# Softmax normalisation of the second attention moved from TensorE transposes to VectorE 32×32 block transposes

A Trainium2 kernel in raw Bass, reviewed for correctness before it was run.

## The reference

~~~python
import numpy as np
import jax
import jax.numpy as jnp
def _softmax(x, axis=-1):
    return jax.nn.softmax(x, axis=axis)
def _gelu(x):
    return jax.nn.gelu(x, approximate=True)
def _silu(x):
    return jax.nn.silu(x)
def _sigmoid(x):
    return jax.nn.sigmoid(x)
def _layernorm(x, axis=-1, eps=1e-05):
    m = jnp.mean(x, axis=axis, keepdims=True)
    v = jnp.var(x, axis=axis, keepdims=True)
    return (x - m) / jnp.sqrt(v + eps)
def _scatter_add(tgt, idx, src, axis=0):
    return tgt.at[idx].add(src)
def _segment_sum(src, seg, n):
    return jax.ops.segment_sum(src, seg, n)
kernel_name = 'mk_hybrid_d1_jaxref_r4_74d2f4'
def setup_inputs(seed: int=0):
    np.random.seed(seed)
    _w = jnp.asarray
    def _L0_attn_a_setup():
        import jax, jax.numpy as jnp
        import numpy as np
        import math
        INPUT_WIDTH = 256
        KEY_WIDTH = 64
        VALUE_WIDTH = 64
        NUM_HEADS = 16
        key = jax.random.key(seed)
        k_x, k_q, k_k, k_v, k_p = jax.random.split(key, 5)
        n, s = (2, 512)
        scale = 1.0 / math.sqrt(INPUT_WIDTH)
        X = jax.random.normal(k_x, (n, s, INPUT_WIDTH), dtype=jnp.float32)
        Wq = jax.random.uniform(k_q, (INPUT_WIDTH, NUM_HEADS * KEY_WIDTH), jnp.float32, -scale, scale)
        Wk = jax.random.uniform(k_k, (INPUT_WIDTH, NUM_HEADS * KEY_WIDTH), jnp.float32, -scale, scale)
        Wv = jax.random.uniform(k_v, (INPUT_WIDTH, NUM_HEADS * VALUE_WIDTH), jnp.float32, -scale, scale)
        p_scale = 1.0 / math.sqrt(NUM_HEADS * VALUE_WIDTH)
        Wpost = jax.random.uniform(k_p, (NUM_HEADS * VALUE_WIDTH, INPUT_WIDTH), jnp.float32, -p_scale, p_scale)
        return {'X': X, 'Wq': Wq, 'Wk': Wk, 'Wv': Wv, 'Wpost': Wpost}
    _L0_attn_a_in = _L0_attn_a_setup()
    def _L0_attn_b_setup():
        import jax, jax.numpy as jnp
        import numpy as np
        NUM_HEADS = 16
        EMBED_DIM = 256
        HEAD_DIM = EMBED_DIM // NUM_HEADS
        ROPE_BASE = 10000.0
        def _split_heads(x):
            B, T, _ = x.shape
            return x.reshape(B, T, NUM_HEADS, HEAD_DIM).transpose(0, 2, 1, 3)
        def _rope(q, k):
            T = q.shape[-2]
            half = HEAD_DIM // 2
            dtype = q.dtype
            pos = jnp.arange(T, dtype=dtype)[:, None]
            idx = jnp.arange(half, dtype=dtype)[None, :]
            inv_freq = 1.0 / ROPE_BASE ** (idx / jnp.asarray(half, dtype))
            angles = pos * inv_freq
            sin = jnp.sin(angles)[None, None]
            cos = jnp.cos(angles)[None, None]
            def rot(x):
                x1, x2 = jnp.split(x, 2, axis=-1)
                return jnp.concatenate([x1 * cos - x2 * sin, x1 * sin + x2 * cos], axis=-1)
            return (rot(q), rot(k))
        key = jax.random.key(seed)
        ks = jax.random.split(key, 5)
        B, T, D = (2, 512, EMBED_DIM)
        s = 1.0 / np.sqrt(D)
        return {'x': jax.random.normal(ks[0], (B, T, D), jnp.float32), 'wq_w': jax.random.normal(ks[1], (D, D), jnp.float32) * s, 'wq_b': jnp.zeros((D,), jnp.float32), 'wk_w': jax.random.normal(ks[2], (D, D), jnp.float32) * s, 'wk_b': jnp.zeros((D,), jnp.float32), 'wv_w': jax.random.normal(ks[3], (D, D), jnp.float32) * s, 'wv_b': jnp.zeros((D,), jnp.float32), 'wo_w': jax.random.normal(ks[4], (D, D), jnp.float32) * s, 'wo_b': jnp.zeros((D,), jnp.float32)}
    _L0_attn_b_in = _L0_attn_b_setup()
    def _L0_ffn_setup():
        import jax, jax.numpy as jnp
        import numpy as np
        EPS = 1e-05
        def _quantize(W):
            gamma = jnp.mean(jnp.abs(W))
            return jnp.clip(jnp.round(W / (gamma + EPS)), -1.0, 1.0)
        key = jax.random.key(seed)
        k_x, k_w1, k_b1, k_w2, k_b2 = jax.random.split(key, 5)
        n_embd = 256
        d_ff = 4 * n_embd
        B, S = (4, 1024)
        bound1 = 1.0 / np.sqrt(n_embd)
        bound2 = 1.0 / np.sqrt(d_ff)
        x = jax.random.normal(k_x, (B, S, n_embd), dtype=jnp.float32)
        W1 = jax.random.uniform(k_w1, (d_ff, n_embd), jnp.float32, -bound1, bound1)
        b1 = jax.random.uniform(k_b1, (d_ff,), jnp.float32, -bound1, bound1)
        W2 = jax.random.uniform(k_w2, (n_embd, d_ff), jnp.float32, -bound2, bound2)
        b2 = jax.random.uniform(k_b2, (n_embd,), jnp.float32, -bound2, bound2)
        return {'x': x, 'W1': W1, 'b1': b1, 'W2': W2, 'b2': b2}
    _L0_ffn_in = _L0_ffn_setup()
    _d = {'L0_attn_a_X': _L0_attn_a_in['X'], 'L0_attn_a_Wq': _L0_attn_a_in['Wq'], 'L0_attn_a_Wk': _L0_attn_a_in['Wk'], 'L0_attn_a_Wv': _L0_attn_a_in['Wv'], 'L0_attn_a_Wpost': _L0_attn_a_in['Wpost'], 'L0_attn_b_wq_w': _L0_attn_b_in['wq_w'], 'L0_attn_b_wq_b': _L0_attn_b_in['wq_b'], 'L0_attn_b_wk_w': _L0_attn_b_in['wk_w'], 'L0_attn_b_wk_b': _L0_attn_b_in['wk_b'], 'L0_attn_b_wv_w': _L0_attn_b_in['wv_w'], 'L0_attn_b_wv_b': _L0_attn_b_in['wv_b'], 'L0_attn_b_wo_w': _L0_attn_b_in['wo_w'], 'L0_attn_b_wo_b': _L0_attn_b_in['wo_b'], 'L0_ffn_W1': _L0_ffn_in['W1'], 'L0_ffn_b1': _L0_ffn_in['b1'], 'L0_ffn_W2': _L0_ffn_in['W2'], 'L0_ffn_b2': _L0_ffn_in['b2']}
    _x0 = _d['L0_attn_a_X']
    _d['L0_attn_a_X'] = jax.random.normal(jax.random.fold_in(jax.random.key(seed), 1), (16, 512, 256), dtype=_x0.dtype)
    del _x0
    return _d
def reference(L0_attn_a_X, L0_attn_a_Wq, L0_attn_a_Wk, L0_attn_a_Wv, L0_attn_a_Wpost, L0_attn_b_wq_w, L0_attn_b_wq_b, L0_attn_b_wk_w, L0_attn_b_wk_b, L0_attn_b_wv_w, L0_attn_b_wv_b, L0_attn_b_wo_w, L0_attn_b_wo_b, L0_ffn_W1, L0_ffn_b1, L0_ffn_W2, L0_ffn_b2):
    def _L0_attn_a_ref(X, Wq, Wk, Wv, Wpost):
        import jax, jax.numpy as jnp
        import numpy as np
        import math
        INPUT_WIDTH = 256
        KEY_WIDTH = 64
        VALUE_WIDTH = 64
        NUM_HEADS = 16
        n, s, _ = X.shape
        Q = (X @ Wq).reshape(n, s, NUM_HEADS, KEY_WIDTH)
        K = (X @ Wk).reshape(n, s, NUM_HEADS, KEY_WIDTH)
        V = (X @ Wv).reshape(n, s, NUM_HEADS, VALUE_WIDTH)
        inv_sqrt_d = 1.0 / math.sqrt(KEY_WIDTH)
        raw_attn = jnp.einsum('bshe,bthe->bsth', Q, K * inv_sqrt_d)
        attn = jax.nn.softmax(raw_attn, axis=2)
        A = jnp.einsum('bsth,bthe->bshe', attn, V).reshape(n, s, NUM_HEADS * VALUE_WIDTH)
        A = jax.nn.gelu(A, approximate=False)
        P = A @ Wpost
        return X + P
    def _L0_attn_b_ref(x, wq_w, wq_b, wk_w, wk_b, wv_w, wv_b, wo_w, wo_b):
        import jax, jax.numpy as jnp
        import numpy as np
        NUM_HEADS = 16
        EMBED_DIM = 256
        HEAD_DIM = EMBED_DIM // NUM_HEADS
        ROPE_BASE = 10000.0
        def _split_heads(x):
            B, T, _ = x.shape
            return x.reshape(B, T, NUM_HEADS, HEAD_DIM).transpose(0, 2, 1, 3)
        def _rope(q, k):
            T = q.shape[-2]
            half = HEAD_DIM // 2
            dtype = q.dtype
            pos = jnp.arange(T, dtype=dtype)[:, None]
            idx = jnp.arange(half, dtype=dtype)[None, :]
            inv_freq = 1.0 / ROPE_BASE ** (idx / jnp.asarray(half, dtype))
            angles = pos * inv_freq
            sin = jnp.sin(angles)[None, None]
            cos = jnp.cos(angles)[None, None]
            def rot(x):
                x1, x2 = jnp.split(x, 2, axis=-1)
                return jnp.concatenate([x1 * cos - x2 * sin, x1 * sin + x2 * cos], axis=-1)
            return (rot(q), rot(k))
        B, T, D = x.shape
        q = _split_heads(x @ wq_w + wq_b)
        k = _split_heads(x @ wk_w + wk_b)
        v = _split_heads(x @ wv_w + wv_b)
        q, k = _rope(q, k)
        scale = HEAD_DIM ** (-0.5)
        logits = jnp.einsum('bhqd,bhkd->bhqk', q, k) * scale
        attn = jax.nn.softmax(logits, axis=-1)
        y = jnp.einsum('bhqk,bhkd->bhqd', attn, v)
        y = y.transpose(0, 2, 1, 3).reshape(B, T, D)
        return y @ wo_w + wo_b
    def _L0_ffn_ref(x, W1, b1, W2, b2):
        import jax, jax.numpy as jnp
        import numpy as np
        EPS = 1e-05
        def _quantize(W):
            gamma = jnp.mean(jnp.abs(W))
            return jnp.clip(jnp.round(W / (gamma + EPS)), -1.0, 1.0)
        Wq1 = _quantize(W1)
        Wq2 = _quantize(W2)
        h = jax.nn.relu(jnp.einsum('bsd,fd->bsf', x, Wq1) + b1)
        out = jnp.einsum('bsf,df->bsd', h, Wq2) + b2
        return out
    x = L0_attn_a_X
    x = x + _L0_attn_a_ref(_layernorm(x, axis=-1), L0_attn_a_Wq, L0_attn_a_Wk, L0_attn_a_Wv, L0_attn_a_Wpost)
    x = x + _L0_ffn_ref(_layernorm(x, axis=-1), L0_ffn_W1, L0_ffn_b1, L0_ffn_W2, L0_ffn_b2)
    x = x + _L0_attn_b_ref(_layernorm(x, axis=-1), L0_attn_b_wq_w, L0_attn_b_wq_b, L0_attn_b_wk_w, L0_attn_b_wk_b, L0_attn_b_wv_w, L0_attn_b_wv_b, L0_attn_b_wo_w, L0_attn_b_wo_b)
    x = x + _L0_ffn_ref(_layernorm(x, axis=-1), L0_ffn_W1, L0_ffn_b1, L0_ffn_W2, L0_ffn_b2)
    return x
_drawn_inputs = setup_inputs
def setup_inputs(seed=0):
    import zlib
    import numpy as np
    out = dict(_drawn_inputs(seed))
    spreads = {'L0_attn_b_wq_b': (0.0, 0.8),
     'L0_attn_b_wk_b': (0.0, 0.8),
     'L0_attn_b_wv_b': (0.0, 2.0),
     'L0_attn_b_wo_b': (0.0, 2.0)}
    factors = {'L0_attn_a_Wq': 8.0,
     'L0_attn_a_Wk': 8.0,
     'L0_attn_a_Wv': 8.0,
     'L0_attn_a_Wpost': 8.0,
     'L0_attn_b_wq_w': 8.0,
     'L0_attn_b_wk_w': 8.0,
     'L0_attn_b_wv_w': 8.0,
     'L0_attn_b_wo_w': 8.0,
     'L0_ffn_b1': 8.0,
     'L0_ffn_b2': 200.0}
    for name, (base, spread) in spreads.items():
        noise = np.random.default_rng([zlib.crc32(name.encode()), seed]).standard_normal(out[name].shape)
        drawn = base * np.exp(spread * noise) if base else spread * noise
        out[name] = jnp.asarray(drawn.astype(out[name].dtype))
    for name, factor in factors.items():
        out[name] = (out[name] * factor).astype(out[name].dtype)
    return out
~~~

## The kernel before

This version passed the check below.

Parts that the change does not touch are left out, as marked.

~~~python
import concourse.bass as bass
from concourse import mybir
from contextlib import ExitStack
def hybrid_block_kernel(nc, X, WQ, WK, WV, WPOST, WB, BQK, BV, WO, BO, W1T, B1, W2T, B2, COS, SIN, X1, OUT):
    F32, F32R = mybir.dt.float32, mybir.dt.float32r
    ALU = mybir.AluOpType
    ACT = mybir.ActivationFunctionType
    AX = mybir.AxisListType
    P = 128
    BATCH, S, D = X.shape
    TB = S // P
    KT = D // P
    DA = WQ.shape[1]
    H = 16
    HA = DA // H
    HB = D // H
    PAIRS = H // 2
    FF = W1T.shape[1]
    FT = FF // P
    QUADS = H // 4
    EPS = 1e-5
    SCALE_A = float(HA) ** -0.5
    SCALE_B = float(HB) ** -0.5
    UNITS = 2 * H
    HS = S // 2
    KB = 1024
    ctx = ExitStack()
    with ctx:
        arena = ctx.enter_context(nc.sbuf_tensor("arena", [P, 206 * KB // 4], F32))
        ARENA = nc.lookup_mloc(arena).addr
# ... lines 31 to 87 left out
        roped_q = at("roped_q", 102, [P, 2, 2, S], F32R)
        roped_k = at("roped_k", 110, [P, 3, 2, S], F32R)
        et = at("et", 50, [P, 5, 2, S])
        heads_b = at("heads_b", 194, [P, QUADS, S])
        weighted = at("weighted", 82, [P, 2, S])
        h32 = at("h32", 186, [P, 4, S])
        m_rows = at("m_rows", 202, [P, 2, 2, P], F32R)
        h_hi = at("h_hi", 154, [P, FT, S], F32R)
        h_lo = at("h_lo", 170, [P, FT, S], F32R)
        qk_flat = (at("q_flat", 154, [P, 2, S]), at("k_flat", 158, [P, 2, S]))
        rot = (at("q_rot", 162, [P, 4, S]), at("k_rot", 170, [P, 4, S]))
        max_b = at("max_b", 1.375, [P, 2, 2, TB])
        recip_b = at("recip_b", 1.5, [P, 2, TB, 4])
        recip_wide = at("recip_wide", 204, [P, TB, 4, 32])
        w1_raw = at("w1_raw", 154, [P, KT, FF])
        w2_raw = at("w2_raw", 162, [P, FT, D])
        wb_raw = [at("wb_raw0", 130, [P, 3 * D]), at("wb_raw1", 133, [P, 3 * D])]
        ones = at("ones", 49, [P, P])
        def ps(name, shape):
            return ctx.enter_context(nc.psum_tensor(name, shape, F32))
        ps_s = ps("ps_s", [P, 4, S])
        ps_t = ps("ps_t", [P, 2, S])
        ps_o = ps("ps_o", [P, S])
        ps_m = ps("ps_m", [P, S])
        banks = [ps_t[:, 0, :], ps_t[:, 1, :], ps_m[:, :]]
        def sem(name):
            return ctx.enter_context(nc.semaphore(name))
# ... lines 115 to 146 left out
        max_done = sem("max_done")
        a_exp_done = sem("a_exp_done")
        exp_done = sem("exp_done")
        recip_ready = sem("recip_ready")
        e_normed = sem("e_normed")
        a_values_done = sem("a_values_done")
        values_done = sem("values_done")
        gelu_done = sem("gelu_done")
        heads_high = sem("heads_high")
        parts_ready = sem("parts_ready")
        hi_ready = sem("hi_ready")
        res_ready = sem("res_ready")
        widened = sem("widened")
        st_done = sem("st_done")
        a_copied = sem("a_copied")
        copied = sem("copied")
        m_high = sem("m_high")
        max_in = [sem(f"max_in{i}") for i in range(PAIRS)]
        h_split = sem("h_split")
        hi_copied = sem("hi_copied")
        biased = sem("biased")
        rope_step = sem("rope_step")
        turned = sem("turned")
        first_turned = sem("first_turned")
        high_ready = sem("high_ready")
# ... lines 172 to 174 left out
        def rows_of(tile):
            return tile[:, :].rearrange("p (o d) -> p o d", o=1).to_broadcast([P, TB, D])
        def passes(xs_hi, xs_lo, hi, lo):
            for k in range(KT):
# ... lines 179 to 197 left out
        def wait_emptied(engine, fill):
            engine.wait_ge(bank_freed[fill % 3], fill // 3 + 1)
        def emptied(ins, fill):
            ins.then_inc(bank_freed[fill % 3], 1)
        UNITS_ALL = BATCH * UNITS
        XT, QK_FIRST, VALUE_SLOTS = -10, -8, ((-6, -5, -2, -1), (3, 3, 7, 15))
        POST = ((27, 31), (42, 43))
        STATS, AGGREGATE, POWER, NORMALISE = (-17, -16), -15, -15, (-13, -12)
        RESIDUAL, LOAD_X, SAVE_X, STACK_FIRST = 13, -20, 44, -6
        GELUS = (19, 35)
        HEADS_HIGH, HEADS_LOW = ((20, 20, 21, 21), (36, 36, 37, 37)), ((20, 21, 22, 23), (36, 37, 38, 39))
        FIRST_A, LAST_A, LATE = -21, UNITS_ALL + 18, 4
        LAST_QK, LAST_POST = ("qk", PAIRS - 1, 1, BATCH - 1), ("post", 1, 1, BATCH - 1)
        LOAD_W1, LOAD_W2, LOAD_WB, SPLIT, ABS = 500, 503, 506, (511, 512), (503, 506)
        GAMMA, QUANTISE, SCALE, CLEAR = 508, (509, 510), 514, (513, 514)
        FIRST_SPLIT, SPLIT_OF_PAIR = (-12, -9, -6, -5, -4, -3), ((1, 2), (4, 5))
        SHIFT = 554
# ... lines 215 to 241 left out
        L = 11
        XT0, UP0 = (-89.8, -88.8), (-83.9, -83, -81.5, -80, -79, -77.5, -76, -75)
        DOWN0, XTB = (-71.5, -69.5, -67.5, -65.5), (-47.9, -46.9)
        QK, VB = (-41.5, -40, -38, -36), (-34, -33.5, -31.6, -31.1)
        WO1, XT1 = (98.5, 100.5, 104.5, 106.5), (118.1, 119.1)
        UP1, DOWN1 = (128, 129, 130.5, 132, 133, 134.5, 136.5, 138.5), (140.5, 142.5, 146.5, 148.5)
        NORM = {"ffn0": (-104, -102, -99, -95, -94), "attn": (-67, -64, -63, -60, -59), "ffn1": (103, 108, 109, 114, 115)}
        BIAS = {"ffn0": -88, "attn": -57, "ffn1": 119}
        ROTATE, HIGHS, LOWS = (-39, -37, -35, -34, -32, -30), (-34, -33, -29, -28), (-33, -32, -28, -27)
        STACK = (-18, -16, -11, -9, 5, 7, 21, 23)
        SLOT = 2 * UNITS
        FIRST, LAST = -60, UNITS_ALL + 76
        plan = []
        for s in range(BATCH):
            plan += [(XT0[k], "transpose", "ffn0", k, s) for k in range(KT)]
            plan += [(UP0[f], "up", "ffn0", f, s) for f in range(FT)]
            plan += [(DOWN0[t], "down", "ffn0", t, s) for t in range(TB)]
            plan += [(XTB[k], "transpose", "attn", k, s) for k in range(KT)]
            plan += [(QK[j], "qk", "attn", j, s) for j in range(4)]
            plan += [(VB[t], "v", "attn", t, s) for t in range(TB)]
            plan += [(8 * p + 9.25, "max", "attn", p, s) for p in range(PAIRS)]
            plan += [(16 * g + 41.5, "sum", "attn", g, s) for g in range(QUADS)]
            plan += [(16 * g + 45.5, "recip", "attn", g, s) for g in range(QUADS)]
            plan += [(WO1[t], "wo", "ffn1", t, s) for t in range(TB)]
            plan += [(XT1[k], "transpose", "ffn1", k, s) for k in range(KT)]
            plan += [(UP1[f], "up", "ffn1", f, s) for f in range(FT)]
            plan += [(DOWN1[t], "down", "ffn1", t, s) for t in range(TB)]
        plan = sorted((SLOT * s + at_step, kind, part, i, s) for at_step, kind, part, i, s in plan)
        at_of = {}
        for todo in plan:
            at_of.setdefault(int(todo[0] // 1), []).append(todo[1:])
        steps_of, fill_of, fills = {}, {}, 0
        for slot in range(FIRST_A, LAST + SHIFT):
            if 0 <= slot < UNITS_ALL:
                fill_of["turn", 0, slot], fill_of["turn", 1, slot] = fills, fills + 1
                fills += 2
            for todo in todo_of.get(slot, []):
                fill_of[todo] = fills
                fills += 1
            for step in (2 * (slot - SHIFT), 2 * (slot - SHIFT) + 1):
                for kind, part, i, s in at_of.get(step, []):
                    if kind in ("wo", "down", "v") and i % 2 == 1:
                        fill = fill_of[kind, part, i - 1, s]
                    else:
# ... lines 286 to 300 left out
        with nc.Block() as block:
            @block.sync
            def _(sp):
                def a_stack(n):
# ... lines 305 to 309 left out
                    for h in range(2):
                        src = slice(HA * h, HA * (h + 1))
                        dst = stack_a[:, n % 2, h, :, :].bitcast(F32)
                        sp.dma_start(dst[0:HA, 0, :], raw[src, 0, :]).then_inc(stacked[n % 2], 16)
                        sp.dma_start(dst[0:HA, 1:3, :], raw[src, 2:4, :]).then_inc(stacked[n % 2], 16)
                        sp.dma_start(dst[HA:P, :, :], raw[src, 1:4, :]).then_inc(stacked[n % 2], 16)
                def a_load_x(s):
                    if s >= 2:
# ... lines 318 to 330 left out
                def load_w2_and_rows():
# ... lines 332 to 335 left out
                    sp.dma_start(b1[:, :], B1).then_inc(weights_in, 16)
                    sp.dma_start(b2_rows[:, :], B2.to_broadcast([P, D])).then_inc(weights_in, 16)
                    sp.dma_start(cos[:, :], COS).then_inc(weights_in, 16)
                    sp.dma_start(sin[:, :], SIN).then_inc(weights_in, 16)
                    for rows, src in ((bv_rows, BV), (bo_rows, BO)):
                        sp.dma_start(rows[:, :], src.to_broadcast([P, D])).then_inc(weights_in, 16)
                    sp.wait_ge(consts_set, 1)
                    for j in range(4):
                        sp.dma_start(wo[32 * j:32 * j + HB, :, :], WO[j]).then_inc(weights_in, 16)
                def load_ahead(s):
                    if s:
# ... lines 347 to 351 left out
                def save_ahead(s):
                    sp.wait_ge(biased, nth_norm["attn", s] + 1)
                    sp.dma_start(X1[s, :, :].rearrange("(t p) d -> p t d", p=P), x_ahead[:, :, :]).then_inc(x_saved, 16)
                def load_before(s):
# ... lines 356 to 359 left out
                def save_before(s):
                    for t in (1, TB - 1):
                        wait_emptied(sp, fill_of["down", "ffn1", t, s])
                    sp.dma_start(OUT[s, :, :].rearrange("(t p) d -> p t d", p=P), x_before[:, :, :]).then_inc(x_out, 16)
                def stack(s, pair):
# ... lines 365 to 382 left out
                def max_rows(s, pair):
                    wait_emptied(sp, fill_of["max", "attn", pair, s])
                    for part in range(2):
                        sp.dma_start(q_stack[48 + part:P:64, pair, :].bitcast(F32), m_rows[0:8, pair % 2, part, :].bitcast(F32))\
# ... lines 387 to 425 left out
            def _(pool):
                def a_normalise_exps(u):
                    pool.wait_ge(recip_ready, u + 1)
                    factor = recip[:, u % 4, :].rearrange("p (j o) -> p j o", o=1).to_broadcast([P, 2, S])
                    nc.gpsimd.tensor_tensor(e_a[:, u % 4, :, :], e_a[:, u % 4, :, :], factor, ALU.mult).then_inc(e_normed, 1)
                def a_heads_low(n):
                    pool.wait_ge(heads_high, n + 1)
# ... lines 433 to 440 left out
                def set_gamma_ones():
                    wait_filled(pool, fill_of[LAST_QK])
                    nc.gpsimd.memset(ones[:, :], 1.0)
                    nc.gpsimd.memset(wo[:, :, :], 0.0).then_inc(consts_set, 1)
                def inverse_deviation(part, s):
                    pool.wait_ge(var_ready, nth_norm[part, s] + 1)
                    nc.gpsimd.tensor_tensor(rstd[:, :], rstd[:, :], minus_half[:, :], ALU.pow).then_inc(rstd_ready, 1)
                def add_bias(part, s):
# ... lines 449 to 451 left out
                    nc.gpsimd.tensor_tensor(x_of[part][:, :, :], x_of[part][:, :, :],
                                            rows_of(bo_rows if part == "attn" else b2_rows), ALU.add).then_inc(biased, 1)
                def hidden_low(part, i, s):
                    n = nth_up[part, i, s]
                    pool.wait_ge(hi_copied, n + 1)
                    nc.gpsimd.tensor_tensor(h_lo[:, i, :], h32[:, n % 4, :], h_hi[:, i, :], ALU.subtract).then_inc(h_split, 1)
                def rotate(n, s):
                    i, piece = n // 3, n % 3
                    if piece < 2:
                        wait_emptied(pool, fill_of["qk", "attn", 2 * i + piece, s])
                        half = qk_flat[i][:, piece, :]
                        for m, table in ((0, (cos, sin)[piece]), (2, (sin, cos)[piece])):
                            nc.gpsimd.tensor_tensor(rot[i][:, m + piece, :], half, table[:, :], ALU.mult).then_inc(rope_step, 1)
                    else:
                        pool.wait_ge(rope_step, 8 * s + 4 * i + (0 if s else 4))
                        for m, op in ((0, ALU.subtract), (2, ALU.add)):
                            nc.gpsimd.tensor_tensor(rot[i][:, m, :], rot[i][:, m, :], rot[i][:, m + 1, :], op).then_inc(turned, 1)
                nc.gpsimd.memset(minus_half[:, :], -0.5).then_inc(ident_set, 1)
                nc.gpsimd.memset(ident[:, :], 0.0).then_inc(ident_set, 1)
                pool.wait_ge(ident_set, 2)
                nc.gpsimd.affine_select(out=ident[:, :], in_=ident[:, :], compare_op=ALU.not_equal, fill=1.0,
# ... lines 473 to 502 left out
            def _(pe):
# ... lines 504 to 604 left out
                def values(w):
                    s, quad, keys = w // 16, w % 16 // 4, w % 4
                    pe.wait_ge(exp_done, 2 * w + 2)
                    if keys == 0 and w:
                        pe.wait_ge(copied, w // 4)
                    if keys == 0 and quad == 0:
                        for t in (1, TB - 1):
                            wait_emptied(pe, fill_of["v", "attn", t, s])
                    for h in range(4):
                        last = mm(ps_o[32 * h:32 * (h + 1), :], v_b[:, s % 2, keys, 4 * quad + h, :], et[:, (2 * w + h // 2) % 5, h % 2, :],
                                  start=(keys == 0), stop=(keys == TB - 1))
                    last.then_inc(values_done, 1)
                def product(kind, part, i, s, fill):
                    if fill >= 3 and (kind not in ("wo", "down", "v") or i % 2 == 0):
                        wait_emptied(pe, fill - 3)
                    if kind in ("up", "qk", "v") and i == 0:
                        for k in range(KT):
                            wait_emptied(pe, fill_of["transpose", part, k, s])
                    tokens = slice(i * P, (i + 1) * P)
                    half = bank(fill)[:, (i % 2) * D:(i % 2 + 1) * D]
                    if kind == "wo":
                        if i == 0:
                            for g in range(QUADS):
                                wait_emptied(pe, fill_of["recip", "attn", g, s])
                        for g in range(QUADS):
                            last = mm(half, heads_b[:, g, tokens], wo[:, g, :], start=(g == 0), stop=(g == QUADS - 1))
                    elif kind == "transpose":
                        pe.wait_ge(xn_ready, TB * (nth_norm[part, s] + 1))
                        for t in range(TB):
                            last = nc.tensor.transpose(bank(fill)[:, t * P:(t + 1) * P], xn[:, t, i * P:(i + 1) * P], ident[:, :])
                    elif kind == "up":
                        if part == "ffn0" and s == 0:
                            pe.wait_ge(weights_ready, 1)
                        todo = [(k, xs) for xs in (xh, xl) for k in range(KT)]
                        for m, (k, xs) in enumerate(todo):
                            last = mm(bank(fill), w1[:, k, i * P:(i + 1) * P], xs[:, k, :],
                                      start=(m == 0), stop=(m == len(todo) - 1))
                    elif kind == "down":
                        for f in range(FT):
                            if i == 0:
                                pe.wait_ge(h_split, nth_up[part, f, s] + 1)
                            if part == "ffn0" and s == 0 and f == 0 and i == 0:
                                pe.wait_ge(weights_ready, 2)
                            for m, hidden in enumerate((h_hi, h_lo)):
                                last = mm(half, hidden[:, f, tokens], w2[:, f, :],
                                          start=(f == 0 and m == 0), stop=(f == FT - 1 and m == 1))
                    elif kind == "qk":
                        last = feature_major(bank(fill), xh, xl, wb_hi, wb_lo, i * P)
                    elif kind == "v":
                        last = token_major(half, xh, xl, wb_hi, wb_lo, i, 2 * D, D)
                    elif kind == "max":
                        pe.wait_ge(max_done, UNITS * s + 4 * i + 4)
                        last = nc.tensor.transpose(bank(fill)[0:8, 0:P], max_b[:, i % 2, :, :].rearrange("p h t -> p (h t)"),
                                                   ident[:, :])
                    elif kind == "sum":
                        pe.wait_ge(copied, QUADS * s + i + 1)
                        for t in range(TB):
                            last = nc.tensor.transpose(bank(fill)[:, t * P:(t + 1) * P], weighted[:, i % 2, t * P:(t + 1) * P],
                                                       ident[:, :])
                    else:
                        pe.wait_ge(widened, QUADS * s + i + 1)
                        for t in range(TB):
                            last = nc.tensor.transpose(bank(fill)[:, t * P:(t + 1) * P],
                                                       recip_wide[:, t, :, :].rearrange("p h w -> p (h w)"), ident[:, :])
                    if kind not in ("wo", "down", "v") or i % 2 == 1:
                        last.then_inc(bank_filled[fill % 3], 1)
                for slot in range(FIRST_A, LAST + SHIFT):
                    if slot < LAST_A:
                        if 0 <= slot + 3 < UNITS_ALL:
                            a_scores(slot + 3)
                        if 0 <= slot < UNITS_ALL:
                            a_transposes(slot)
                        if slot % 4 == 0 and 1 <= slot // 4 <= PAIRS * BATCH:
                            a_values(slot // 4 - 1)
                        for todo in todo_of.get(slot, []):
                            a_product(todo)
                    u = slot - SHIFT
# ... lines 682 to 685 left out
                    if (u - L) % 2 == 0 and 0 <= (u - L) // 2 - 1 < UNITS_ALL // 2:
                        values((u - L) // 2 - 1)
                    for step in (2 * u, 2 * u + 1):
                        for todo in steps_of.get(step, []):
                            product(*todo)
            @block.scalar
            def _(act):
# ... lines 693 to 708 left out
                def a_high(todo):
                    kind, a, b, s = todo
                    fill = fill_of[todo]
                    if kind == "x":
                        wait_filled(act, fill)
                        nc.scalar.activation(xh_a[:, a, :], bank(fill), ACT.Copy).then_inc(a_xh_ready, 1)
                    elif kind == "qk":
                        n = PAIRS * s + a
# ... lines 717 to 719 left out
                        nc.scalar.activation(raw_a[:, n % 2, 2 * b, :], bank(fill), ACT.Copy, scale=SCALE_A if b == 0 else 1.0)\
                            .then_inc(hi_ready, 1)
                    elif kind == "v" and value_copy[a][b] == "act":
                        wait_filled(act, fill)
                        if s:
                            act.wait_ge(a_values_done, PAIRS * (s - 1) + 4 * a + 4)
                        emptied(nc.scalar.activation(v_a[:, b, a * S:(a + 1) * S], bank(fill), ACT.Copy), fill)
                def a_gelu(n):
                    act.wait_ge(a_copied, n + 1)
                    nc.scalar.activation(heads_a[:, n % 6, :], heads_a[:, n % 6, :], ACT.Gelu).then_inc(gelu_done, 1)
                def exps(v):
                    act.wait_ge(st_done, v + 1)
                    if v >= 5:
                        act.wait_ge(values_done, (v - 5) // 2 + 1)
                    nc.scalar.activation(et[:, v % 5, :, :], ps_s[:, 2:4, :], ACT.Exp)\
                        .then_inc(exp_done, 1)
                def copy_values(n):
                    act.wait_ge(values_done, 4 * n + 4)
                    if n == 0:
                        act.wait_ge(a_x_out, 16 * BATCH)
                    if n >= 2:
                        wait_emptied(act, fill_of["recip", "attn", (n - 2) % QUADS, (n - 2) // QUADS])
                    nc.scalar.activation(weighted[:, n % 2, :], ps_o[:, :], ACT.Copy).then_inc(copied, 1)
                def empty(kind, part, i, s, fill):
                    if kind == "transpose":
                        wait_filled(act, fill)
                        nc.scalar.activation(xh[:, i, :], bank(fill), ACT.Copy).then_inc(xh_ready, 1)
                    elif kind == "up":
                        n = nth_up[part, i, s]
                        wait_filled(act, fill)
                        if n == 0:
                            act.wait_ge(weights_in, 11 * 16)
                        if n >= 4:
                            act.wait_ge(h_split, n - 3)
                        emptied(nc.scalar.activation(h32[:, n % 4, :], bank(fill), ACT.Relu, bias=b1[:, i:i + 1]), fill)
                    elif kind == "qk":
                        wait_filled(act, fill)
                        if s == 0 and i == 0:
                            act.wait_ge(weights_ready, 3)
                        emptied(nc.scalar.activation(qk_flat[i // 2][:, i % 2, :], bank(fill), ACT.Identity,
                                                     bias=bqk[:, i:i + 1], scale=SCALE_B if i < 2 else 1.0), fill)
                    elif kind == "max":
                        wait_filled(act, fill)
                        if s or i >= 2:
                            act.wait_ge(max_in[(i - 2) % PAIRS], 2 * 16 * (s + (i >= 2)))
                        nc.scalar.activation(m_rows[0:8, i % 2, 0, :], bank(fill)[0:8, 0:P], ACT.Copy).then_inc(m_high, 1)
                def hidden_high(part, i, s, fill):
                    n = nth_up[part, i, s]
                    wait_emptied(act, fill)
                    if n == 0:
                        act.wait_ge(weights_ready, 2)
                    if i == 0:
                        done = s if part == "ffn0" else min(s + 3, BATCH)
                        if done:
                            act.wait_ge(roped, 4 * done)
                    nc.scalar.activation(h_hi[:, i, :], h32[:, n % 4, :], ACT.Copy).then_inc(hi_copied, 1)
                def widen(i, s, fill):
                    wait_emptied(act, fill)
                    if s or i:
                        wait_filled(act, fill_of["recip", "attn", (i - 1) % QUADS, s - (i == 0)])
                    src = recip_b[:, i % 2, :, :].rearrange("p t (h o) -> p t h o", o=1)
                    nc.scalar.activation(recip_wide[:, :, :, :], src.to_broadcast([P, TB, 4, 32]), ACT.Copy).then_inc(widened, 1)
                def parts_high(i, half, s):
                    if s and i == 0 and half == 0:
                        for pair in range(PAIRS):
                            act.wait_ge(b_stacked[pair], 8 * 16 * s)
                    if s == 0 and i == 1:
                        act.wait_ge(first_turned, half + 1)
                    else:
                        act.wait_ge(turned, 4 * s + 2 * i + half + (-1 if s else 1))
                    turned_half = rot[i][:, 2 * half, :]
                    if i == 0:
                        nc.scalar.activation(roped_q[:, 0, half, :], turned_half, ACT.Copy).then_inc(high_ready, 1)
                    else:
                        both = turned_half.rearrange("p (o s) -> p o s", o=1).to_broadcast([P, 2, S])
                        nc.scalar.activation(roped_k[:, 0:2, half, :], both, ACT.Copy).then_inc(high_ready, 1)
                for slot in range(FIRST_A, LAST + SHIFT):
                    if slot < LAST_A:
                        for todo in todo_of.get(slot - 1, []):
                            a_high(todo)
                        if 0 <= slot < UNITS_ALL:
                            a_copy_turned(slot)
                        if 0 <= slot + 3 < UNITS_ALL:
                            a_exps(slot + 3)
                        for s in range(BATCH):
                            for half in range(2):
                                if slot - UNITS * s == GELUS[half] + late(s, half):
                                    for n in range(PAIRS * s + 4 * half, PAIRS * s + 4 * half + 4):
                                        a_gelu(n)
                    for step in (2 * (slot - SHIFT), 2 * (slot - SHIFT) + 1):
                        for todo in steps_of.get(step - 1, []):
                            empty(*todo)
                        for kind, part, i, s, fill in steps_of.get(step - 2, []):
                            if kind == "up":
                                hidden_high(part, i, s, fill)
                        for kind, part, i, s, fill in steps_of.get(step - 3, []):
                            if kind == "sum":
                                widen(i, s, fill)
                        for s in range(BATCH):
                            r = step - SLOT * s
                            if r in HIGHS:
                                n = HIGHS.index(r)
                                parts_high(n // 2, n % 2, s)
                            if r >= 40 and (r - 40) % 16 == 0 and (r - 40) // 16 < QUADS:
                                copy_values(QUADS * s + (r - 40) // 16)
                        if step % 2 == 0 and 0 <= step // 2 - L < UNITS_ALL:
                            exps(step // 2 - L)
            @block.vector
            def _(dve):
                steps = [0]
                def link(ins):
                    steps[0] += 1
                    ins.then_inc(dve_step, 1)
# ... lines 833 to 852 left out
                def a_normalise(s, first):
# ... lines 854 to 856 left out
                    for t in (first, first + 1):
                        nc.vector.tensor_scalar(xn_a[:, t, :], xa_of(s)[:, t, :], mean_var[:, t, 0:1], rstd[:, t:t + 1],
                                                ALU.subtract, ALU.mult).then_inc(a_xn_ready, 1)
                def a_unit_max(u):
                    dve.wait_ge(a_qk_done, u + 1)
                    nc.vector.reduce_max(neg_max[:, u % 4, :], ps_s[:, 2 * (u % 2):2 * (u % 2) + 2, :], AX.X, negate=True)\
                        .then_inc(a_max_done, 1)
                def a_invert(u):
                    dve.wait_ge(a_exp_done, u + 1)
                    if u >= 4:
                        dve.wait_ge(e_normed, u - 3)
                    nc.vector.reciprocal(recip[:, u % 4, :], sums[:, u % 4, :]).then_inc(recip_ready, 1)
                def a_copy_turned(u):
                    fill = fill_of["turn", 0, u]
# ... lines 871 to 938 left out
                def set_value_ones():
                    dve.wait_ge(a_values_done, PAIRS * BATCH)
                    nc.vector.memset(v_b[:, :, :, :, HB:32], 1.0).then_inc(ones_set, 1)
                def scale_biases():
                    dve.wait_ge(weights_in, 11 * 16)
# ... lines 944 to 960 left out
                def normalise(part, s, first):
# ... lines 962 to 964 left out
                    for t in (first, first + 1):
                        nc.vector.tensor_scalar(xn[:, t, :], x_of[part][:, t, :], mean_var[:, t, 0:1], rstd[:, t:t + 1],
                                                ALU.subtract, ALU.mult).then_inc(xn_ready, 1)
                def rotate_first_keys(piece):
                    if piece < 2:
                        wait_emptied(dve, fill_of["qk", "attn", 2 + piece, 0])
                        keys = qk_flat[1][:, piece, :]
                        for m, table in ((0, (cos, sin)[piece]), (2, (sin, cos)[piece])):
# ... lines 973 to 986 left out
                def empty(kind, part, i, s, fill):
                    both = bank(fill).rearrange("p (t d) -> p t d", d=D)
                    if kind in ("wo", "down") and i % 2 == 1:
                        if kind == "wo":
                            dve.wait_ge(before_in, 16 * (s + 1))
                        else:
                            dve.wait_ge(biased, nth_norm[part, s] + 1)
                        wait_filled(dve, fill)
                        x = x_of[part][:, i - 1:i + 1, :]
                        emptied(nc.vector.tensor_tensor(x, x, both, ALU.add), fill)
                    elif kind == "v" and i % 2 == 1:
                        wait_filled(dve, fill)
                        if s == 0:
                            dve.wait_ge(ones_set, 2)
                        if s >= 2:
                            dve.wait_ge(values_done, 16 * (s - 1))
                        bias = bv_rows[:, :].rearrange("p (o h d) -> p o h d", o=1, d=HB).to_broadcast([P, 2, H, HB])
                        emptied(nc.vector.tensor_tensor(v_b[:, s % 2, i - 1:i + 1, :, 0:HB],
                                                        both.rearrange("p t (h d) -> p t h d", d=HB), bias, ALU.add), fill)
                    elif kind == "sum":
                        wait_filled(dve, fill)
                        sums = bank(fill).rearrange("p (t h w) -> p t h w", h=4, w=32)[:, :, :, HB]
                        emptied(nc.vector.reciprocal(recip_b[:, i % 2, :, :], sums), fill)
                    elif kind == "recip":
                        wait_filled(dve, fill)
                        emptied(nc.vector.tensor_tensor(heads_b[:, i, :], weighted[:, i % 2, :], bank(fill), ALU.mult), fill)
                def empty_low(kind, part, i, s, fill):
                    if kind == "transpose":
                        dve.wait_ge(xh_ready, KT * nth_norm[part, s] + i + 1)
                        emptied(nc.vector.tensor_tensor(xl[:, i, :], bank(fill), xh[:, i, :], ALU.subtract), fill)
                    elif kind == "max":
                        dve.wait_ge(m_high, PAIRS * s + i + 1)
                        emptied(nc.vector.tensor_tensor(m_rows[0:8, i % 2, 1, :], bank(fill)[0:8, 0:P], m_rows[0:8, i % 2, 0, :],
                                                        ALU.subtract), fill)
                for slot in range(FIRST_A, LAST + SHIFT):
                    if slot < LAST_A:
                        if 0 <= slot + 2 < UNITS_ALL:
                            a_invert(slot + 2)
                        for todo in todo_of.get(slot - 1, []):
                            a_low(todo)
                        if 0 <= slot + 3 < UNITS_ALL:
# ... lines 1028 to 1045 left out
                    for step in (2 * (slot - SHIFT), 2 * (slot - SHIFT) + 1):
                        for todo in steps_of.get(step - 1, []):
                            empty(*todo)
                        for todo in steps_of.get(step - 2, []):
                            empty_low(*todo)
                        if step % 2 == 0 and 0 <= step // 2 < UNITS_ALL:
                            unit_max(step // 2)
                        for piece, part, s in norm_steps.get(step, []):
                            if piece < 2:
                                statistics(part, s, 2 * piece)
                            elif piece == 2:
                                aggregate(part, s)
                            else:
                                normalise(part, s, 2 * (piece - 3))
                        for s in range(BATCH):
                            r = step - SLOT * s
                            if s == 0 and r in ROTATE[3:]:
                                rotate_first_keys(ROTATE.index(r) - 3)
                            if r in LOWS:
                                n = LOWS.index(r)
                                parts_low(n // 2, n % 2, s)
                    if slot in SPLIT:
                        split_wb(SPLIT.index(slot))
                    if slot in ABS:
                        absolute_sum(ABS.index(slot))
                    if slot == GAMMA + 1:
                        thresholds()
                    if slot in QUANTISE:
                        quantise(QUANTISE.index(slot))
# ... lines 1075 to 1080 left out
def kernel(**inputs):
    import numpy as np
    import concourse.bacc as bacc
    from concourse.bass_utils import run_bass_kernel_spmd
    def get(name):
        return np.asarray(inputs["L0_" + name])
    half, tokens = 8, 512
# ... lines 1088 to 1090 left out
    cos = np.ascontiguousarray(np.tile(np.cos(angles).astype(np.float32).T, (16, 1)))
    sin = np.ascontiguousarray(np.tile(np.sin(angles).astype(np.float32).T, (16, 1)))
# ... lines 1093 to 1106 left out
    args = [nc.dram_tensor(name, a.shape, mybir.dt.from_np(a.dtype), kind="ExternalInput").ap()
            for name, a in arrays.items()]
    x1 = nc.dram_tensor("X1", arrays["X"].shape, mybir.dt.float32, kind="Internal").ap()
    out = nc.dram_tensor("OUT", arrays["X"].shape, mybir.dt.float32, kind="ExternalOutput").ap()
# ... lines 1111 to 1114 left out
~~~

## The change

The second attention used to normalise each quad of heads by transposing the weighted values on TensorE, inverting the sums, widening the reciprocals on ScalarE, transposing those back and multiplying. The new version keeps that work on VectorE. It block-transposes `weighted` so that tokens lie on partitions, inverts the sum column, scales each 32-wide row in place, and block-transposes the result into `heads_b`. This frees two PSUM bank fills per quad and a ScalarE pass, and a `scaled` semaphore replaces `widened` and the waits on the old fills.

~~~diff
--- before.py
+++ after.py
@@ -96,10 +96,10 @@
         h_lo = at("h_lo", 170, [P, FT, S], F32R)
         qk_flat = (at("q_flat", 154, [P, 2, S]), at("k_flat", 158, [P, 2, S]))
         rot = (at("q_rot", 162, [P, 4, S]), at("k_rot", 170, [P, 4, S]))
         max_b = at("max_b", 1.375, [P, 2, 2, TB])
-        recip_b = at("recip_b", 1.5, [P, 2, TB, 4])
-        recip_wide = at("recip_wide", 204, [P, TB, 4, 32])
+        recip_b = at("recip_b", 1.5, [P, S // 32])
+        token_rows = at("token_rows", 204, [P, S])
         w1_raw = at("w1_raw", 154, [P, KT, FF])
         w2_raw = at("w2_raw", 162, [P, FT, D])
         wb_raw = [at("wb_raw0", 130, [P, 3 * D]), at("wb_raw1", 133, [P, 3 * D])]
         ones = at("ones", 49, [P, P])
@@ -155,9 +155,9 @@
         heads_high = sem("heads_high")
         parts_ready = sem("parts_ready")
         hi_ready = sem("hi_ready")
         res_ready = sem("res_ready")
-        widened = sem("widened")
+        scaled = sem("scaled")
         st_done = sem("st_done")
         a_copied = sem("a_copied")
         copied = sem("copied")
         m_high = sem("m_high")
@@ -259,10 +259,8 @@
             plan += [(XTB[k], "transpose", "attn", k, s) for k in range(KT)]
             plan += [(QK[j], "qk", "attn", j, s) for j in range(4)]
             plan += [(VB[t], "v", "attn", t, s) for t in range(TB)]
             plan += [(8 * p + 9.25, "max", "attn", p, s) for p in range(PAIRS)]
-            plan += [(16 * g + 41.5, "sum", "attn", g, s) for g in range(QUADS)]
-            plan += [(16 * g + 45.5, "recip", "attn", g, s) for g in range(QUADS)]
             plan += [(WO1[t], "wo", "ffn1", t, s) for t in range(TB)]
             plan += [(XT1[k], "transpose", "ffn1", k, s) for k in range(KT)]
             plan += [(UP1[f], "up", "ffn1", f, s) for f in range(FT)]
             plan += [(DOWN1[t], "down", "ffn1", t, s) for t in range(TB)]
@@ -623,10 +621,9 @@
                     tokens = slice(i * P, (i + 1) * P)
                     half = bank(fill)[:, (i % 2) * D:(i % 2 + 1) * D]
                     if kind == "wo":
                         if i == 0:
-                            for g in range(QUADS):
-                                wait_emptied(pe, fill_of["recip", "attn", g, s])
+                            pe.wait_ge(scaled, QUADS * (s + 1))
                         for g in range(QUADS):
                             last = mm(half, heads_b[:, g, tokens], wo[:, g, :], start=(g == 0), stop=(g == QUADS - 1))
                     elif kind == "transpose":
                         pe.wait_ge(xn_ready, TB * (nth_norm[part, s] + 1))
@@ -655,18 +652,8 @@
                     elif kind == "max":
                         pe.wait_ge(max_done, UNITS * s + 4 * i + 4)
                         last = nc.tensor.transpose(bank(fill)[0:8, 0:P], max_b[:, i % 2, :, :].rearrange("p h t -> p (h t)"),
                                                    ident[:, :])
-                    elif kind == "sum":
-                        pe.wait_ge(copied, QUADS * s + i + 1)
-                        for t in range(TB):
-                            last = nc.tensor.transpose(bank(fill)[:, t * P:(t + 1) * P], weighted[:, i % 2, t * P:(t + 1) * P],
-                                                       ident[:, :])
-                    else:
-                        pe.wait_ge(widened, QUADS * s + i + 1)
-                        for t in range(TB):
-                            last = nc.tensor.transpose(bank(fill)[:, t * P:(t + 1) * P],
-                                                       recip_wide[:, t, :, :].rearrange("p h w -> p (h w)"), ident[:, :])
                     if kind not in ("wo", "down", "v") or i % 2 == 1:
                         last.then_inc(bank_filled[fill % 3], 1)
                 for slot in range(FIRST_A, LAST + SHIFT):
                     if slot < LAST_A:
@@ -737,9 +724,9 @@
                     act.wait_ge(values_done, 4 * n + 4)
                     if n == 0:
                         act.wait_ge(a_x_out, 16 * BATCH)
                     if n >= 2:
-                        wait_emptied(act, fill_of["recip", "attn", (n - 2) % QUADS, (n - 2) // QUADS])
+                        act.wait_ge(scaled, n - 1)
                     nc.scalar.activation(weighted[:, n % 2, :], ps_o[:, :], ACT.Copy).then_inc(copied, 1)
                 def empty(kind, part, i, s, fill):
                     if kind == "transpose":
                         wait_filled(act, fill)
@@ -772,14 +759,8 @@
                         done = s if part == "ffn0" else min(s + 3, BATCH)
                         if done:
                             act.wait_ge(roped, 4 * done)
                     nc.scalar.activation(h_hi[:, i, :], h32[:, n % 4, :], ACT.Copy).then_inc(hi_copied, 1)
-                def widen(i, s, fill):
-                    wait_emptied(act, fill)
-                    if s or i:
-                        wait_filled(act, fill_of["recip", "attn", (i - 1) % QUADS, s - (i == 0)])
-                    src = recip_b[:, i % 2, :, :].rearrange("p t (h o) -> p t h o", o=1)
-                    nc.scalar.activation(recip_wide[:, :, :, :], src.to_broadcast([P, TB, 4, 32]), ACT.Copy).then_inc(widened, 1)
                 def parts_high(i, half, s):
                     if s and i == 0 and half == 0:
                         for pair in range(PAIRS):
                             act.wait_ge(b_stacked[pair], 8 * 16 * s)
@@ -811,11 +792,8 @@
                             empty(*todo)
                         for kind, part, i, s, fill in steps_of.get(step - 2, []):
                             if kind == "up":
                                 hidden_high(part, i, s, fill)
-                        for kind, part, i, s, fill in steps_of.get(step - 3, []):
-                            if kind == "sum":
-                                widen(i, s, fill)
                         for s in range(BATCH):
                             r = step - SLOT * s
                             if r in HIGHS:
                                 n = HIGHS.index(r)
@@ -1002,15 +980,21 @@
                             dve.wait_ge(values_done, 16 * (s - 1))
                         bias = bv_rows[:, :].rearrange("p (o h d) -> p o h d", o=1, d=HB).to_broadcast([P, 2, H, HB])
                         emptied(nc.vector.tensor_tensor(v_b[:, s % 2, i - 1:i + 1, :, 0:HB],
                                                         both.rearrange("p t (h d) -> p t h d", d=HB), bias, ALU.add), fill)
-                    elif kind == "sum":
-                        wait_filled(dve, fill)
-                        sums = bank(fill).rearrange("p (t h w) -> p t h w", h=4, w=32)[:, :, :, HB]
-                        emptied(nc.vector.reciprocal(recip_b[:, i % 2, :, :], sums), fill)
-                    elif kind == "recip":
-                        wait_filled(dve, fill)
-                        emptied(nc.vector.tensor_tensor(heads_b[:, i, :], weighted[:, i % 2, :], bank(fill), ALU.mult), fill)
+                def invert_sums(n):
+                    dve.wait_ge(copied, n + 1)
+                    link(nc.vector.transpose(token_rows[:, :], weighted[:, n % 2, :]))
+                    sums_of = token_rows[:, :].rearrange("p (b w) -> p b w", w=32)[:, :, HB]
+                    link(nc.vector.reciprocal(recip_b[:, :], sums_of))
+                def scale_heads(n):
+                    s, g = n // QUADS, n % QUADS
+                    if s and g == 0:
+                        wait_filled(dve, fill_of["wo", "ffn1", TB - 1, s - 1])
+                    rows = token_rows[:, :].rearrange("p (b w) -> p b w", w=32)
+                    factor = recip_b[:, :].rearrange("p (b o) -> p b o", o=1).to_broadcast([P, S // 32, 32])
+                    link(nc.vector.tensor_tensor(rows, rows, factor, ALU.mult))
+                    nc.vector.transpose(heads_b[:, g, :], token_rows[:, :]).then_inc(scaled, 1)
                 def empty_low(kind, part, i, s, fill):
                     if kind == "transpose":
                         dve.wait_ge(xh_ready, KT * nth_norm[part, s] + i + 1)
                         emptied(nc.vector.tensor_tensor(xl[:, i, :], bank(fill), xh[:, i, :], ALU.subtract), fill)
@@ -1058,8 +1042,12 @@
                             else:
                                 normalise(part, s, 2 * (piece - 3))
                         for s in range(BATCH):
                             r = step - SLOT * s
+                            if r >= 42 and (r - 42) % 16 == 0 and (r - 42) // 16 < QUADS:
+                                invert_sums(QUADS * s + (r - 42) // 16)
+                            if r >= 44 and (r - 44) % 16 == 0 and (r - 44) // 16 < QUADS:
+                                scale_heads(QUADS * s + (r - 44) // 16)
                             if s == 0 and r in ROTATE[3:]:
                                 rotate_first_keys(ROTATE.index(r) - 3)
                             if r in LOWS:
                                 n = LOWS.index(r)
~~~

## The check

The check is the build for the chip, then a run in the instruction-level simulator with its race detector on. The run must end, and the outputs must be finite and agree with the reference within bounds. The ways it can end:

A. it passes
B. a data race: two accesses to the same memory (SBUF, PSUM or DRAM) that nothing orders, a PSUM bank conflict among them
C. a semaphore race: a wait that different increments can meet, or an increment or clear that is not ordered with a wait and can change what the wait sees
D. deadlock or hang: instructions wait on each other for ever, whether the build finds the cycle, the simulator stops, or the run times out
E. NaN or inf turns up in an output or on the way
F. wrong values: finite, but they differ from the reference by more than the check allows
G. a read of memory that was never written or still holds another tile's data, or an access out of bounds
H. the build refuses the kernel: no space, an operand or instruction that the hardware rules do not allow, or a check of the builder such as low-precision accumulation
I. the chip stops the program with an error

## The review, before the run

**Layout.** `weighted` holds feature w of head h at partition 32h+w, with the sum of exponentials in rows 16 to 31. The Trainium skill's VectorE page says the Vector transpose flips each 32×32 block independently. So `token_rows[32h+j, 32b+w]` is feature w of token 32b+j. Column `HB` is that token's sum, and `recip_b` of `[P, S // 32]` holds one reciprocal per (head, token). The second transpose restores the layout `wo` reads. Rows 16 to 31 become about 1 and meet zero rows of `wo`, as before. All 128 rows of `weighted` come from `ps_o`, so nothing unwritten is read.

**RAW inside VectorE.** Transpose to reciprocal, reciprocal to multiply, and multiply to final transpose all pass through `link`, which counts `dve_step`. Its tail is not shown. The argument needs it to wait there, because that page shows same-engine read-after-write going stale.

**`token_rows` and `recip_b` are single buffers.** Inversion runs at steps 42, 58, 74, 90 and scaling at 44, 60, 76, 92, plus 64 per sequence. Quad n is therefore scaled before quad n+1 is inverted, across sequences too (92, then 106). The multiply is linked before `recip_b` is rewritten. The last transpose's read of `token_rows` has no direct wait before the next overwrite. It precedes that write on the same in-order engine. Bank fills and normalisation steps between them also make VectorE wait on work that follows that transpose.

**`weighted`.** ScalarE writes slot n%2 after `act.wait_ge(scaled, n - 1)`, so `scale_heads(n - 2)` is done. The only reader, the first transpose of n−2, finished before that. The read of n waits on `copied, n + 1`.

**`heads_b`.** `wo` waits for `scaled` at 4(s+1), which is all four quads. The next sequence's g=0 write waits on the fill of `wo` i=3 of s−1, which TensorE signals on its last product. `wo` runs at 98 to 106 and the rewrite comes at 108. Quads g>0 follow in VectorE order. `save_before` already looks up odd indices in the same way for `down`.

**Deadlock.** For quad n, TensorE finishes values at step 38+16n, ScalarE copies at 40+16n, and VectorE inverts at 42+16n. VectorE formerly waited at 42 for a TensorE fill that itself waited on `copied`, so this wait is no stricter. ScalarE's wait for `scaled` looks back to step 12+16n. `wo` at 98 looks back to 92.

**Bank fills.** Removing plan entries renumbers fills through `fill_of`. The fill three back is now the same or earlier, and no more fills than before fall between the halves of a `wo`, `down` or `v` pair. No cycle or PSUM overlap can appear that was absent before. `bank_freed` stays ordered because fill F+3 waits for F.

**Lost indirect ordering.** `m_rows` keeps `max_in`. `max_b` is ordered by VectorE emptying the earlier max fill. `ps_o` keeps `copied`. `xh`, `h32` and `et` do not depend on the deleted fills.

**Space and first use.** `token_rows` is 2 KiB at 204, the same bytes as `recip_wide`. `recip_b` shrinks. The first write follows `copied`, hence the `a_x_out` wait and every TensorE instruction of the first attention.

**Operands.** The broadcast factor uses the same `to_broadcast` idiom as elsewhere. Both multiply inputs start at partition 0. Free size 512 and 128 partitions divide by 32.

**Numerics.** The reciprocal and product are the same fp32 operations on the same values.

**Least trusted place.** The unlinked reuse of `token_rows` between quads, together with the builder accepting an fp32 `[128, 512]` Vector transpose.

A 0.86, B 0.04, C 0.01, D 0.02, E 0.01, F 0.03, G 0.01, H 0.02, I 0.00
Forecast: A

## The result

The version failed with a data race.

~~~text
RaceCondition: Single-core race (core 0)
WRITE(token_rows_113) without proper synchronization with prior op READ(token_rows_113) which is DVE instruction #4250, but this WRITE is only synchronized with DVE instructions through #4249.
Prior Instruction I-50046 : DVE StreamTranspose wait:S[dve_step]>=264 out=[dt.float32@heads_b_101_set+1024:[[2048, 128], [1, 512]]] in=[dt.float32@token_rows_113_set:[[512, 128], [1, 512]]]  update:S[scaled]++1
Current Instruction I-50054 : DVE StreamTranspose wait:S[copied]>=64 out=[dt.float32@token_rows_113_set:[[512, 128], [1, 512]]] in=[dt.float32@weighted_102_set+512:[[1024, 128], [1, 512]]]  update:S[dve_step]++1
~~~

## The repair

A later version passed the same check. Against the failing version:

~~~diff
--- before.py
+++ after.py
@@ -977,18 +977,20 @@
                         if s == 0:
                             dve.wait_ge(ones_set, 2)
                         if s >= 2:
                             dve.wait_ge(values_done, 16 * (s - 1))
                         bias = bv_rows[:, :].rearrange("p (o h d) -> p o h d", o=1, d=HB).to_broadcast([P, 2, H, HB])
                         emptied(nc.vector.tensor_tensor(v_b[:, s % 2, i - 1:i + 1, :, 0:HB],
                                                         both.rearrange("p t (h d) -> p t h d", d=HB), bias, ALU.add), fill)
                 def invert_sums(n):
                     dve.wait_ge(copied, n + 1)
+                    if n:
+                        dve.wait_ge(scaled, n)
                     link(nc.vector.transpose(token_rows[:, :], weighted[:, n % 2, :]))
                     sums_of = token_rows[:, :].rearrange("p (b w) -> p b w", w=32)[:, :, HB]
                     link(nc.vector.reciprocal(recip_b[:, :], sums_of))
                 def scale_heads(n):
                     s, g = n // QUADS, n % QUADS
                     if s and g == 0:
                         wait_filled(dve, fill_of["wo", "ffn1", TB - 1, s - 1])
                     rows = token_rows[:, :].rearrange("p (b w) -> p b w", w=32)
                     factor = recip_b[:, :].rearrange("p (b o) -> p b o", o=1).to_broadcast([P, S // 32, 32])
~~~

## Why

**The lines.** `token_rows` is one buffer for all quads. `scale_heads(n)` ends with `nc.vector.transpose(heads_b[:, g, :], token_rows[:, :]).then_inc(scaled, 1)`, which reads it. The next `invert_sums` begins with `link(nc.vector.transpose(token_rows[:, :], weighted[:, n % 2, :]))`, which overwrites it. Before that write the failing `invert_sums` itself waits only on `dve.wait_ge(copied, n + 1)`.

**Which quads the tool names.** With 16 sequences and four quads each, `copied>=64` means n = 63. The prior instruction writes `heads_b` at +1024, which is g = 2. That fits n = 62, the last scaling before it.

**Why `copied` does not cover it.** ScalarE's `copy_values(63)` waits on `act.wait_ge(scaled, n - 1)`, that is 62 increments: quads 0 to 61. So `copied` at 64 carries the knowledge that quad 61 is finished, one quad too few. The final transpose of quad 62 gives increment 63, and nothing waits for it before quad 63's inversion. VectorE's knowledge stops at the linked multiply, whose `dve_step` the prior instruction itself waited for. This matches "through #4249" against #4250.

**Why the last pair.** For other quads an unrelated chain appears to close the gap. Scaling runs at steps 44, 60, 76, 92 and the next inversion 14 steps later.

- `unit_max` for the last unit of pair i runs at 64s + 8i + 6.
- TensorE's max transpose for that pair runs at 8i + 9, after `pe.wait_ge(max_done, UNITS * s + 4 * i + 4)`.
- VectorE empties it at 8i + 11, after `m_high`.

This is a round trip from VectorE to VectorE.

| scale → invert | `unit_max` | emptied |
|---|---|---|
| 44 → 58 | 46 | 51 |
| 60 → 74 | 62 | 67 |
| 76 → 90 | 78 | 83 |
| 92 → 106 | 94 | 99 |

The last two rows use the next sequence's pairs. For s = 15 there is none: `unit_max` stops at UNITS_ALL = 512, so its last step is 1022, while quad 62 is scaled at 960 + 76 = 1036 and quad 63 inverted at 1050.

VectorE does empty two `down` fills of s = 14 in between, at steps 1039 and 1045. Their TensorE products wait on hidden values and on older freed banks, not on VectorE work after quad 62's transpose.

**What was lost.** The deleted `widen` guarded the single buffer `recip_wide` against reuse, with `wait_filled(act, fill_of["recip", "attn", (i - 1) % QUADS, s - (i == 0)])`. Its replacement has no such guard.

**The repair.** `if n:` and `dve.wait_ge(scaled, n)` make the overwrite wait for n completions of the final transpose, quads 0 to n − 1. Only `scale_heads` is seen to increment `scaled`, and `scale_heads(n - 1)` stands earlier in VectorE order, so the count is exact and the wait cannot deadlock. It cures the missing order for every n instead of relying on neighbouring work. These are the only lines the repair adds.

**Not settled.** The body of `unit_max` and the tail of `link` are not printed. That earlier quads were ordered by the max chain is inferred from step numbers and from the tool reporting this pair; no run isolates it.

## On a chip

Harm on a chip looks unlikely but is not shown either way. The VectorE page of the Trainium skill measures stale data for a same-engine read after an unwaited write, and finds one intervening VectorE instruction enough to remove it; here the hazard is a write after a read, which that page does not measure, and by the step numbers two `down` evacuations stand between the two transposes. No chip run is shown.

## The review in hindsight

The review named the right spot, "The unlinked reuse of `token_rows` between quads", yet gave B only 0.04 and forecast A.

Two steps went wrong. "It precedes that write on the same in-order engine" treats issue order as ordering, though the review's own RAW paragraph demanded waits on the same engine. "Bank fills and normalisation steps between them also make VectorE wait on work that follows that transpose" was asserted for every quad without step numbers.

The code allowed the check. `plan` runs over `range(BATCH)` and `unit_max` is bounded by `UNITS_ALL`, so steps 1036 to 1050 contain no max work. The other link was already in the review's `weighted` paragraph: `act.wait_ge(scaled, n - 1)` stops at quad n − 2, so through that wait `copied` says nothing of quad n − 1.

The deadlock, `weighted`, `heads_b` and layout arguments are not contradicted by any run.

## What to carry to other kernels

When a chain of work moves onto one engine with a single scratch buffer, look for a wait between the last read of one trip and the first write of the next; the race detector asks for it on VectorE even though the queue is in order. For each existing wait, work out in trip numbers which earlier trip it vouches for. If the order comes only from neighbouring pipeline work, test the last trips, where that work may have run out. When deleted code guarded a reused buffer, check that its replacement does too.
